# Transformer layer: normalised latent decayed attention, then routed top-two expert feed-forward

A Trainium2 kernel in raw Bass, and a series of changes to it. Each change is traced through the code, then its result is given.

The kernel runs four stages in turn: `prologue`, `attention`, `router` and `experts`, each with its own instruction stream per engine inside `nc.Block()`. The prologue loads eight blocks of 512 tokens, normalises them, transposes them into `xT` through PSUM banks 4 and 5, and forms the V values in banks 6 and 7. The router projects the attention output, normalises it, adds the input, normalises the sum, builds logits in bank 0 and picks two experts per token, and the last stage applies the shared and routed experts. Inside a block, work on different engines is ordered by explicit semaphores; in the router many start at `PRIME`, and the local `wait` adds `PRIME` to its count. Counts quoted for that `wait` leave the prime out unless stated.

## The inputs

The reference program's inputs, by name, type and shape:

~~~text
L0_attn_x: float32 [2, 2048, 256]
L0_attn_W_q: float32 [256, 256]
L0_attn_W_k: float32 [256, 256]
L0_attn_W_v: float32 [256, 256]
L0_attn_W_o: float32 [256, 256]
L0_attn_W_down_kv: float32 [256, 64]
L0_attn_W_up_k: float32 [64, 256]
L0_attn_W_up_v: float32 [64, 256]
L0_ffn_router_w: float32 [256, 16]
L0_ffn_wg_r: float32 [16, 256, 64]
L0_ffn_wu_r: float32 [16, 256, 64]
L0_ffn_wd_r: float32 [16, 64, 256]
L0_ffn_wg_s: float32 [2, 256, 128]
L0_ffn_wu_s: float32 [2, 256, 128]
L0_ffn_wd_s: float32 [2, 128, 256]
~~~

## The kernel

This version passes the check below. Parts that the changes do not touch are left out, as marked.

~~~python
import numpy as np
import concourse.bass as bass
from concourse import mybir
from contextlib import ExitStack
F32 = mybir.dt.float32
U32 = mybir.dt.uint32
I32 = mybir.dt.int32
BF16 = mybir.dt.bfloat16
ALU = mybir.AluOpType
ACT = mybir.ActivationFunctionType
AX = mybir.AxisListType
P = 128
B, S, D = 2, 2048, 256
T = B * S
H, HD = 16, 16
LAT = 64
DECAY = 0.01
KD = D // P
STRIP = 32
KT = S // P
CH = 512
QC = S // CH
CT = CH // P
NB = T // CH
NE, MR = 16, 64
NSH, MS = 2, 128
HT = (NSH * MS + NE * MR) // P
EPT = P // MR
LN_EPS = 1e-5
TOP_EPS = 1e-9
SAFE = 60.0
PRIME = 2
def emit(nc, io):
    ctx = ExitStack()
    with ctx:
        sb = lambda n, s, d=F32: ctx.enter_context(nc.sbuf_tensor(n, s, d))
        sem = lambda n: ctx.enter_context(nc.semaphore(n))
        ident = sb("ident", [P, P])
        small = sb("small", [P, 1152])
        xT = sb("xT", [P, KD, T])
        V_all = sb("V_all", [P, B * H, KT, HD])
        decay = sb("decay", [P, 2, S])
        w_qk = sb("w_qk", [P, 2, KD, D])
        w_unit = sb("w_unit", [P, 2, KD, P])
        stack = sb("stack", [P, 2, 4, S], BF16)
        part = sb("part", [P, 2, 2, 3, CH], BF16)
        work = sb("work", [P, 13312])
        ps = ctx.enter_context(nc.psum_tensor("ps", [P, 8, CH], F32))
        dram = lambda n, s: nc.dram_tensor(n, s, F32, kind="Internal").ap()
        attn_dram = dram("attn_dram", [T, D])
        parts_dram = nc.dram_tensor("parts_dram", [4, 3, B * H, HD, S], BF16, kind="Internal").ap()
        common = dict(nc=nc, io=io, sb=sb, sem=sem, ident=ident, xT=xT, V_all=V_all, decay=decay, small=small,
                      w_qk=w_qk, w_unit=w_unit, stack=stack, part=part, work=work, ps=ps,
                      attn_dram=attn_dram, parts_dram=parts_dram)
        prologue(**common)
        attention(**common)
        router(**common)
        experts(**common)
def carve(t, at, *shape):
    n = int(np.prod(shape))
    v = t[:, at:at + n]
    names = "abcd"[:len(shape)]
    if len(shape) > 1:
        v = v.rearrange(f"p ({' '.join(names)}) -> p {' '.join(names)}", **{k: s for k, s in zip(names[1:], shape[1:])})
    return v
def prologue(nc, io, sem, ident, xT, V_all, decay, small, w_qk, work, ps, **_):
    w_k = carve(work, 0, KD, D)
    w_v = carve(work, 512, KD, D)
    w_q = carve(work, 1024, KD, D)
    w_kv = carve(work, 1536, KD, D)
    w_kvT = carve(work, 2048, KD, D)
    w_dn = carve(work, 2560, KD, LAT)
    w_uk = carve(work, 2688, D)
    w_uv = carve(work, 2944, D)
    w_cT = carve(work, 3200, D)
    w_veff = carve(work, 3456, KD, D)
    xin = carve(work, 4096, 4, CT, D)
    xn = carve(work, 8192, 2, CT, D)
    bn = carve(small, 0, NB, CT, 6)
    mv = carve(small, 192, NB, CT, 2)
    ve = carve(small, 256, NB, CT)
    rs = carve(small, 288, NB, CT)
    mhalf = carve(small, 320, CT)
    ident_in, w_in, dec_in = sem("ident_in"), sem("w_in"), sem("dec_in")
    dec_ones = sem("dec_ones")
    x_in = [sem(f"x_in{i}") for i in range(4)]
    kv_sum, kvT_ps, kvT_sb = sem("kv_sum"), sem("kvT_ps"), sem("kvT_sb")
    cT_ps, cT_sb, eff_ps, eff_sb = sem("cT_ps"), sem("cT_sb"), sem("eff_ps"), sem("eff_sb")
    stats, aggr, var_eps, rstd, xn_ready = sem("stats"), sem("aggr"), sem("var_eps"), sem("rstd"), sem("xn_ready")
    half_set, xT_ps, xT_sb, v_ps, v_sb = sem("half_set"), sem("xT_ps"), sem("xT_sb"), sem("v_ps"), sem("v_sb")
    x_dram = io["L0_attn_x"].rearrange("b s d -> (b s) d").rearrange("(n j p) d -> n p j d", j=CT, p=P)
    rows = lambda w: w.rearrange("(k p) n -> p k n", p=P)
    with nc.Block() as block:
        @block.sync
        def _(sp):
            sp.dma_start(ident[:, :], io["c_ident"]).then_inc(ident_in, 16)
            for dst, name in ((w_k, "L0_attn_W_k"), (w_v, "L0_attn_W_v"), (w_dn, "L0_attn_W_down_kv"), (w_q, "L0_attn_W_q")):
                sp.dma_start(dst, rows(io[name])).then_inc(w_in, 16)
            sp.dma_start(w_uk[0:LAT], io["L0_attn_W_up_k"]).then_inc(w_in, 16)
            sp.dma_start(w_uv[0:LAT], io["L0_attn_W_up_v"]).then_inc(w_in, 16)
            for n in range(NB):
                if n >= 4:
                    sp.wait_ge(xn_ready, n - 3)
                sp.dma_start(xin[:, n % 4], x_dram[n]).then_inc(x_in[n % 4], 16)
            for r in range(P // STRIP):
                for sign in range(2):
                    sp.dma_start(decay[STRIP * r:STRIP * (r + 1), sign, :], io["c_decay"][sign]).then_inc(dec_in, 16)
            sp.wait_ge(w_in, 6 * 16)
            sp.wait_ge(dec_in, 8 * 16)
        @block.gpsimd
        def _(pool):
            nc.gpsimd.memset(mhalf, -0.5).then_inc(half_set, 1)
            pool.wait_ge(half_set, 1)
            for n in range(NB):
                pool.wait_ge(var_eps, n + 1)
                nc.gpsimd.tensor_tensor(rs[:, n], ve[:, n], mhalf, ALU.pow).then_inc(rstd, 1)
        @block.vector
        def _(dve):
            def normalise(n):
                dve.wait_ge(rstd, n + 1)
                if n >= 2:
                    dve.wait_ge(xT_ps, 2 * (n - 1))
                for j in range(CT):
                    i = nc.vector.tensor_scalar(xn[:, n % 2, j], xin[:, n % 4, j], mv[:, n, j, 0:1],
                                                rs[:, n, j:j + 1], ALU.subtract, ALU.mult)
                i.then_inc(xn_ready, 1)
            dve.wait_ge(w_in, 6 * 16)
            nc.vector.tensor_tensor(w_kv, w_k, w_v, ALU.add).then_inc(kv_sum, 1)
            nc.vector.tensor_copy(w_qk[:, 0], w_q)
            for n in range(NB):
                dve.wait_ge(x_in[n % 4], 16 * (n // 4 + 1))
                for j in range(CT):
                    i = nc.vector.bn_stats(bn[:, n, j], xin[:, n % 4, j])
                i.then_inc(stats, 1)
                dve.wait_ge(stats, n + 1)
                for j in range(CT):
                    i = nc.vector.bn_aggr(mv[:, n, j], bn[:, n, j])
                i.then_inc(aggr, 1)
                dve.wait_ge(aggr, n + 1)
                nc.vector.tensor_scalar(ve[:, n], mv[:, n, :, 1], LN_EPS, None, ALU.add).then_inc(var_eps, 1)
                if n == 1:
                    dve.wait_ge(eff_ps, 1)
                    nc.vector.tensor_copy(w_qk[:, 1], ps[:, 2, :].rearrange("p (k n) -> p k n", k=KD))
                    nc.vector.tensor_copy(w_veff, ps[:, 3, :].rearrange("p (k n) -> p k n", k=KD)).then_inc(eff_sb, 1)
                if n >= 1:
                    normalise(n - 1)
            normalise(NB - 1)
        @block.tensor
        def _(pe):
            pe.wait_ge(ident_in, 16)
            pe.wait_ge(kv_sum, 1)
            for k in range(KD):
                for i in range(KD):
                    m = nc.tensor.transpose(ps[:, 0, k * D + i * P:k * D + (i + 1) * P], w_kv[:, i, k * P:(k + 1) * P], ident[:, :])
            m.then_inc(kvT_ps, 1)
            pe.wait_ge(kvT_sb, 1)
            for k in range(KD):
                m = nc.tensor.matmul(ps[0:LAT, 1, 0:D], w_dn[:, k], w_kvT[:, k], start=k == 0, stop=k == KD - 1)
            m.then_inc(cT_ps, 1)
            pe.wait_ge(cT_sb, 1)
            for bank, up in ((2, w_uk), (3, w_uv)):
                for k in range(KD):
                    m = nc.tensor.matmul(ps[:, bank, k * D:(k + 1) * D], w_cT[0:LAT, k * P:(k + 1) * P], up[0:LAT], start=True, stop=True)
            m.then_inc(eff_ps, 1)
            for n in range(NB):
                pe.wait_ge(xn_ready, n + 1)
                if n >= 1:
                    pe.wait_ge(xT_sb, 2 * n)
                for k in range(KD):
                    for j in range(CT):
                        m = nc.tensor.transpose(ps[:, 4 + k, j * P:(j + 1) * P], xn[:, n % 2, j, k * P:(k + 1) * P], ident[:, :])
                    m.then_inc(xT_ps, 1)
                if n == 0:
                    pe.wait_ge(eff_sb, 1)
                pe.wait_ge(xT_sb, 2 * n + 2)
                for j in range(CT):
                    if j % 2 == 0 and n >= 1:
                        pe.wait_ge(v_sb, 2 * (n - 1) + j // 2 + 1)
                    for k in range(KD):
                        at = (n * CT + j) * P
                        m = nc.tensor.matmul(ps[:, 6 + j // 2, (j % 2) * D:(j % 2 + 1) * D], xT[:, k, at:at + P],
                                             w_veff[:, k], start=k == 0, stop=k == KD - 1)
                    if j % 2:
                        m.then_inc(v_ps, 1)
        @block.scalar
        def _(act):
            act.wait_ge(kvT_ps, 1)
            nc.scalar.copy(w_kvT, ps[:, 0, :].rearrange("p (k n) -> p k n", k=KD)).then_inc(kvT_sb, 1)
            act.wait_ge(cT_ps, 1)
            nc.scalar.copy(w_cT[0:LAT], ps[0:LAT, 1, 0:D]).then_inc(cT_sb, 1)
            for n in range(NB):
                for k in range(KD):
                    act.wait_ge(xT_ps, 2 * n + k + 1)
                    nc.scalar.copy(xT[:, k, n * CH:(n + 1) * CH], ps[:, 4 + k, :]).then_inc(xT_sb, 1)
                for i in range(2):
                    act.wait_ge(v_ps, 2 * n + i + 1)
                    b, kt = divmod(n * CT + 2 * i, KT)
                    for j in range(2):
                        v = nc.scalar.copy(V_all[:, b * H:(b + 1) * H, kt + j], ps[:, 6 + i, j * D:(j + 1) * D].rearrange("p (h d) -> p h d", h=H))
                    v.then_inc(v_sb, 1)
def attention(nc, io, sb, sem, ident, xT, V_all, decay, small, w_qk, w_unit, stack, part, work, ps, attn_dram, parts_dram, **_):
# ... lines 202 to 221 left out
    QL, QU, KL, KU = range(4)
    ACC = 6
# ... lines 224 to 227 left out
    cst_in, vg_set, stack_set, mneg_set = sem("cst_in"), sem("vg_set"), sem("stack_set"), sem("mneg_set")
    wait = lambda eng, name, v: eng.wait_ge(s_[name], v + PRIME)
    prime = lambda eng, *ns: [eng.sem_inc(s_[n], PRIME) for n in ns]
    NSTEP = KT
    HALF = S // 2
    NHALF = 2 * NSTEP
    NPAIR = B * H // 2
    PPU = P // HD // 2
    ROWS = 6 * HD
    SCALE = 1.0 / D ** 0.5
    chunk = lambda c: slice(c * CH, (c + 1) * CH)
    def guarded(eng, slot, body, counts):
        eng.wait_ge(cst_in, 2 * 16)
        wait(eng, "flag", slot + 1)
        flag = eng.value_load(flags[0:1, slot:slot + 1] if isinstance(slot, int) else flags[0:1, bass.ds(slot, 1)], min_val=0, max_val=1)
        with eng.If(flag == 1):
# ... lines 244 to 265 left out
    def buffer_used(par, n, s):
        return n * NSTEP + (s - 1 if par == 0 and s < 2 else s - 2)
    def pairs(eng, pair):
        pair(0, True, True, False)
        with eng.Fori(1, NPAIR - PPU) as it:
# ... lines 271 to 274 left out
    with nc.Block() as block:
        @block.sync
        def _(sp):
            sp.dma_start(dmask, io["c_diag"][0]).then_inc(cst_in, 16)
            sp.dma_start(dmaskT, io["c_diag"][1]).then_inc(cst_in, 16)
            def load_stack(m, par):
                for kind in range(4):
                    for row, pt in enumerate((0, 0, 0, 1, 1, 2) if kind in (QL, QU) else (0, 1, 2, 0, 1, 0)):
                        src = parts_dram[kind, pt, bass.ds(m, 1)].rearrange("o d s -> (o d) s")
                        sp.dma_start(stack[row * HD:(row + 1) * HD, par, kind, :], src).then_inc(s_[f"stk{par}"], 16)
            def store_parts(unit, c, which, k):
                wait(sp, "prep_sb", k + 1)
                for a in range(2):
                    kind = 2 * which + a
                    dst = parts_dram[kind].rearrange("i h d s -> i (h d) s")
                    dst = dst[:, bass.ds(unit * P, P), bass.ds(c * CH, CH)].rearrange("i r s -> r i s")
                    sp.dma_start(dst, part[:, which, a]).then_inc(s_[f"out{which}"], 16)
            def store_att(it):
                wait(sp, "att_sb", 2 * it + 2)
                dst = attn_dram.rearrange("(b t p) (u d) -> b u p t d", b=B, p=P, d=2 * HD)
                sp.dma_start(dst[bass.ds(it // (H // 2), 1), bass.ds(it % (H // 2), 1)].rearrange("b u p t d -> p (b u t) d"), att).then_inc(s_["att_out"], 16)
            def shift_rows(m, par):
                wait(sp, "mx_link", 4 * (m + 1))
                for q in (QL, QU):
                    for i in range(3):
                        dst = stack[ROWS + i:ROWS + i + 1, par, q, :].rearrange("a (t p) -> a t p", p=P)
                        sp.dma_start(dst, mrow3[0:KT, i, :]).then_inc(s_["mx_rows"], 16)
            for c in range(QC):
                for which in range(2):
                    store_parts(0, c, which, 2 * c + which)
            for which in range(2):
                wait(sp, f"out{which}", 32 * QC)
            sp.wait_ge(stack_set, 4)
            load_stack(0, 0)
            guarded(sp, 0, lambda: shift_rows(0, 0), {"mx_rows": 6 * 16})
            def pair(it, prep, first, last):
                for par in range(2):
                    n = it * 2 + par
                    end = last and par
                    if not end:
                        wait(sp, "sc_ps", n * NHALF)
                        if not first:
                            for which in range(2):
                                wait(sp, f"out{which}", ((it + par) // PPU + 1) * (32 * QC))
                        load_stack(n + 1, 1 - par)
                    if par == 0 and not first:
# ... lines 321 to 330 left out
        def _(pool):
            prime(pool, "dg", "bd_all", "vg", "w", "att_out", "stk0", "stk1", "out0", "out1", "mx_rows")
            def values(m, par):
                nc.gpsimd.tensor_copy(Vg[:, par, :, 0:HD], V_all[:, bass.ds(m, 1)].rearrange("p o k d -> p (o k) d")).then_inc(s_["vg"], 1)
            def weights(half):
                nc.gpsimd.tensor_copy(w_unit[:, :, :, :], w_qk[:, :, :, bass.ds(half * P, P)]).then_inc(s_["w"], 1)
            weights(0)
            nc.gpsimd.memset(Vg, 0.0).then_inc(vg_set, 1)
            pool.wait_ge(vg_set, 1)
            nc.gpsimd.memset(Vg.rearrange("p a k c -> p (a k) c")[:, :, HD:HD + 1], 1.0).then_inc(vg_set, 1)
            pool.wait_ge(vg_set, 2)
            values(0, 0)
            def bounds(slot):
                wait(pool, "bd", slot + 1)
                nc.gpsimd.tensor_tensor(after_bd, bound[:, 0:1], bound[:, 1:2], ALU.mult)
                nc.gpsimd.partition_all_reduce(bound_all, bound, P, bass.bass_isa.ReduceOp.max).then_inc(s_["bd_all"], 1)
            def place_diagonal(n, par, kt):
                if kt == 0:
# ... lines 349 to 481 left out
        def _(pe):
            prime(pe, *"proj_ps sc_ps pv_done oT_ps d_ps mx_ps mxT_ps z_ps".split())
            def project(at, which, bank):
                for k in range(KD):
                    m = nc.tensor.matmul(ps[:, bank], w_unit[:, which, k], xT[:, k, at:at + CH] if isinstance(at, int) else xT[:, k, bass.ds(at, CH)],
                                         start=k == 0, stop=k == KD - 1)
                m.then_inc(s_["proj_ps"], 1)
# ... lines 489 to 502 left out
            def transposes(m, par):
                wait(pe, "o_sb", m + 1)
                for j in range(CT):
                    i = nc.tensor.transpose(ps[:, ACC + par, j * P:(j + 1) * P], O_sb[:, j * P:(j + 1) * P], ident[:, :])
                i.then_inc(s_["oT_ps"], 1)
# ... lines 508 to 513 left out
            def maxima(m, par, bank):
# ... lines 515 to 525 left out
                wait(pe, "mx_neg", m + 1)
                nc.tensor.transpose(ps[:, bank, 0:P], mneg, ident[:, :]).then_inc(s_["mxT_ps"], 1)
                wait(pe, "mx_link", 4 * m + 1)
                wait(pe, "mx_rows", (m + 1) * (6 * 16))
                for c in range(QC):
                    if c:
                        wait(pe, "z_add", m * QC + c)
                    nc.tensor.matmul(ps[:, bank], stack[ROWS:ROWS + 3, par, KL, 0:P], stack[ROWS:ROWS + 3, par, QL, chunk(c)],
                                     start=True, stop=True).then_inc(s_["z_ps"], 1)
            wait(pe, "w", 1)
            for k in range(2 * QC):
# ... lines 537 to 548 left out
            guarded(pe, 0, lambda: maxima(0, 0, ACC + 1), counts)
            def pair(it, prep, first, last):
                for par in range(2):
                    n = it * 2 + par
# ... lines 553 to 593 left out
        def _(act):
            prime(act, "exp_done", "dexp")
            def pair(it, prep, first, last):
                for par in range(2):
                    n = it * 2 + par
                    wait(act, "d_sb", (n + 1) * QC)
                    wait(act, "z_add", (n + 1) * QC)
                    nc.scalar.activation(diag_s[:, par], diag_s[:, par], ACT.Exp, scale=SCALE).then_inc(s_["dexp"], 1)
                    for s in range(NSTEP):
                        for half in range(2):
                            wait(act, "sc_ps", n * NHALF + 2 * s + half + 1)
                            if half == 0:
                                wait(act, "pv_done", buffer_used(par, n, s))
                            src = ps[:, half_of(s, half):half_of(s, half) + 2].rearrange("p a b -> p (a b)")
                            a, z = half * HALF, (half + 1) * HALF
                            own = s * P
                            parts = [(a, z)] if not a <= own < z else [x for x in ((a, own), (own + P, z)) if x[0] < x[1]]
                            for lo, hi in parts:
                                e = nc.scalar.activation(probs[:, probs_of(par, s), lo:hi], src[:, lo - a:hi - a], ACT.Exp, scale=SCALE)
                            e.then_inc(s_["exp_done"], 1)
            pairs(act, pair)
def comb_views(decay, w_unit):
    combT = decay[0:3 * NE].rearrange("p a t -> p (a t)").bitcast(BF16)[:, 0:T]
    sel = w_unit[0:3 * NE].rearrange("p a k n -> p (a k n)").bitcast(BF16).rearrange("p (h m) -> p h m", m=P)
    return combT, sel
def router(nc, io, sem, ident, xT, V_all, decay, small, w_qk, w_unit, stack, part, work, ps, attn_dram, **_):
    x1 = V_all[:, :, :, :].rearrange("p h k d -> p h (k d)")
    combT, sel = comb_views(decay, w_unit)
    NT = T // P
# ... lines 623 to 648 left out
    s_ = {n: sem("r_" + n) for n in names}
    wait = lambda eng, name, v: eng.wait_ge(s_[name], v + PRIME)
    prime = lambda eng, *ns: [eng.sem_inc(s_[n], PRIME) for n in ns]
    a_in, xr_in, c_in = [sem(f"a_in{i}") for i in range(2)], [sem(f"xr_in{i}") for i in range(2)], sem("c_in")
# ... lines 653 to 656 left out
    ffn_in = sem("ffn_in")
    a_dram = attn_dram.rearrange("(n j p) d -> p n j d", j=CT, p=P)
    x_dram = io["L0_attn_x"].rearrange("b s d -> (b s) d").rearrange("(n j p) d -> p n j d", j=CT, p=P)
    w_up, w_dn = ffn_weights(stack)
    w_o = w_qk[:, 0]
    y_of = lambda par, j: ps[:, 2 + 2 * par + j // 2, (j % 2) * D:(j % 2 + 1) * D]
    rows_of = lambda n: slice(n * CH, (n + 1) * CH) if isinstance(n, int) else bass.ds(n * CH, CH)
    def loop(eng, body):
        with eng.Fori(0, NB // 2) as i:
            for par in range(2):
                body(i * 2 + par, par, i)
    def skewed(eng, body):
        with eng.Fori(0, NB // 2 - 2) as i:
            for j in range(2):
                body(i * 2 + j + 1, 1 - j, 2)
        for n in range(NB - 3, NB + 1):
            body(n, n % 2, min(NB - 1 - n, 2))
    with nc.Block() as block:
        @block.sync
        def _(sp):
            sp.dma_start(at_in[:, 0], a_dram[:, 0]).then_inc(a_in[0], 16)
            sp.dma_start(w_o, io["L0_attn_W_o"].rearrange("(k p) n -> p k n", p=P)).then_inc(c_in, 16)
            sp.dma_start(x_in[:, 0], x_dram[:, 0]).then_inc(xr_in[0], 16)
            sp.dma_start(at_in[:, 1], a_dram[:, 1]).then_inc(a_in[1], 16)
            sp.dma_start(w_r, io["L0_ffn_router_w"].rearrange("(k p) n -> p k n", p=P)).then_inc(c_in, 16)
            sp.dma_start(iota, io["c_iota"]).then_inc(c_in, 16)
            sp.dma_start(sel_f, io["c_sel"]).then_inc(c_in, 16)
            sp.dma_start(x_in[:, 1], x_dram[:, 1]).then_inc(xr_in[1], 16)
            rows = lambda w: w.rearrange("(k p) m -> p k m", p=P)
            def reload(n, par):
                sp.wait_ge(aT_ps, n + 1)
                sp.dma_start(at_in[:, par], a_dram[:, bass.ds(n + 2, 1)].rearrange("p o j d -> p (o j) d")).then_inc(a_in[par], 16)
                sp.wait_ge(x1_sb, n + 1)
                sp.dma_start(x_in[:, par], x_dram[:, bass.ds(n + 2, 1)].rearrange("p o j d -> p (o j) d")).then_inc(xr_in[par], 16)
            def expert_weights(i, first, count):
                r, s = ("L0_ffn_wg_r", "L0_ffn_wu_r")[i], ("L0_ffn_wg_s", "L0_ffn_wu_s")[i]
                for e in range(first, first + count):
                    if e < NSH:
                        dst, src = w_up[:, i, :, e], io[s][e]
                    else:
                        e -= NSH
                        dst, src = w_up[:, i, :, NSH + e // EPT, (e % EPT) * MR:(e % EPT + 1) * MR], io[r][e]
                    sp.dma_start(dst, rows(src)).then_inc(ffn_in, 16)
            NW = NSH + NE
            reload(0, 0)
            expert_weights(0, 0, NW // 2)
            reload(1, 1)
            expert_weights(0, NW // 2, NW // 2)
            reload(2, 0)
            expert_weights(1, 0, NW // 2)
            reload(3, 1)
            expert_weights(1, NW // 2, NW // 2)
            reload(4, 0)
            reload(5, 1)
            sp.dma_start(w_dn[:, 0:NSH], io["L0_ffn_wd_s"].rearrange("e m d -> m e d")).then_inc(ffn_in, 16)
            sp.dma_start(w_dn[:, NSH:], io["L0_ffn_wd_r"].rearrange("(h e) m d -> (e m) h d", e=EPT)).then_inc(ffn_in, 16)
            sp.wait_ge(ffn_in, 16 * (2 * NW + 2))
        @block.gpsimd
        def _(pool):
            nc.gpsimd.memset(mhalf, -0.5).then_inc(pool_set, 1)
            nc.gpsimd.tensor_copy(ident_b, ident[:, :]).then_inc(pool_set, 1)
            pool.wait_ge(pool_set, 2)
            def body(n, par, i):
                pool.wait_ge(ve1, n + 1)
                nc.gpsimd.tensor_tensor(rstd1, var1, mhalf, ALU.pow).then_inc(rs1, 1)
                pool.wait_ge(ve2, n + 1)
                nc.gpsimd.tensor_tensor(rstd2, var2, mhalf, ALU.pow).then_inc(rs2, 1)
                pool.wait_ge(rs2, n + 1)
                nc.gpsimd.tensor_tensor(shift2, neg_mean, rstd2, ALU.mult).then_inc(sh2, 1)
            loop(pool, body)
            pool.wait_ge(c_in, 4 * 16)
            nc.gpsimd.tensor_copy(sel, sel_f).then_inc(pool_set, 1)
        @block.vector
        def _(dve):
            prime(dve, "y_used")
            LINKS = 5
            def body(n, par, i):
                count = [0]
                def link(ins):
                    count[0] += 1
                    ins.then_inc(dve_c, 1)
                    dve.wait_ge(dve_c, n * LINKS + count[0])
                dve.wait_ge(y_ps, n + 1)
                for j in range(CT):
                    i_ = nc.vector.bn_stats(bn1[:, j], y_of(par, j))
                link(i_)
                nc.vector.memset(var1, LN_EPS)
                for j in range(CT):
                    i_ = nc.vector.bn_aggr(mv1[:, j], bn1[:, j])
                link(i_)
                nc.vector.tensor_tensor(var1, var1, mv1[:, :, 1], ALU.add).then_inc(ve1, 1)
                dve.wait_ge(rs1, n + 1)
                for j in range(CT):
                    i_ = nc.vector.tensor_scalar(yn[:, j], y_of(par, j), mv1[:, j, 0:1], rstd1[:, j:j + 1], ALU.subtract, ALU.mult)
                i_.then_inc(s_["y_used"], 1)
                dve.wait_ge(xr_in[par], i * 16 + 16)
                wait(dve, "x1_used", n - 1)
                wait(dve, "y_used", n + 1)
                nc.vector.tensor_tensor(x1b[:, par], yn, x_in[:, par], ALU.add).then_inc(x1_sb, 1)
                dve.wait_ge(x1_sb, n + 1)
                for j in range(CT):
                    i_ = nc.vector.bn_stats(bn2[:, j], x1b[:, par, j])
                link(i_)
                if i is not None:
                    wait(dve, "x1_used", n)
                nc.vector.memset(var2, LN_EPS)
                for j in range(CT):
                    i_ = nc.vector.bn_aggr(mv2[:, j], bn2[:, j])
                link(i_)
                nc.vector.tensor_scalar(neg_mean, mv2[:, :, 0], -1.0, None, ALU.mult)
                link(nc.vector.tensor_tensor(var2, var2, mv2[:, :, 1], ALU.add))
                dve.sem_inc(ve2, 1)
                assert count[0] == LINKS, count
            loop(dve, body)
            done = [0]
            def step(ins):
                done[0] += 1
                ins.then_inc(top_c, 1)
                dve.wait_ge(top_c, done[0])
            bc = lambda v, w: v.unsqueeze(2).to_broadcast([P, NT, w])
            dve.wait_ge(c_in, 4 * 16)
            wait(dve, "lg_sb", NB)
            step(nc.vector.tensor_reduce(lmax, lg, AX.X, ALU.max))
            nc.vector.tensor_tensor(lg, lg, bc(lmax, NE), ALU.subtract).then_inc(lsub_sb, 1)
            dve.wait_ge(ex_sb, 1)
            nc.vector.tensor_reduce(zsum, ex, AX.X, ALU.add)
            for t in range(NT):
                i_ = nc.vector.max(top[:, t], ex[:, t])
            step(i_)
            nc.vector.scalar_tensor_tensor(den, zsum, TOP_EPS, top[:, :, 0], ALU.mult, ALU.add)
            for t in range(NT):
                i_ = nc.vector.max_index(idx[:, t], top[:, t], ex[:, t])
            step(i_)
            nc.vector.tensor_copy(idxf, idx)
            step(nc.vector.tensor_tensor(den, den, top[:, :, 1], ALU.add))
            nc.vector.tensor_tensor(first, iota.unsqueeze(1).to_broadcast([P, NT, NE]), bc(idxf[:, :, 0], NE), ALU.is_equal)
            nc.vector.tensor_tensor(comb, iota.unsqueeze(1).to_broadcast([P, NT, NE]), bc(idxf[:, :, 1], NE), ALU.is_equal)
            step(nc.vector.reciprocal(den, den))
            step(nc.vector.tensor_tensor(wts, top[:, :, 0:2], bc(den, 2), ALU.mult))
            nc.vector.tensor_tensor(first, first, bc(wts[:, :, 0], NE), ALU.mult)
            step(nc.vector.tensor_tensor(comb, comb, bc(wts[:, :, 1], NE), ALU.mult))
            step(nc.vector.tensor_tensor(comb, comb, first, ALU.add))
            step(nc.vector.tensor_copy(comb3[:, :, 0:NE], comb))
            step(nc.vector.tensor_tensor(comb, comb, comb3[:, :, 0:NE], ALU.subtract))
            step(nc.vector.tensor_copy(comb3[:, :, NE:2 * NE], comb))
            nc.vector.tensor_tensor(comb3[:, :, 2 * NE:], comb, comb3[:, :, NE:2 * NE], ALU.subtract).then_inc(comb_sb, 1)
            for n in range(0, NB, 2):
                dve.wait_ge(comb_ps, n + 1)
                nc.vector.tensor_copy(combT[:, n * CH:(n + 1) * CH], ps[0:3 * NE, n]).then_inc(comb_out, 1)
        @block.tensor
        def _(pe):
            prime(pe, "x2_ps", "lg_ps")
            def transpose_att(n, par, i, lg):
                pe.wait_ge(a_in[par], i * 16 + 16)
                if lg:
                    wait(pe, "lg_sb", n - 3)
                for k in range(KD):
                    for j in range(CT):
                        m = nc.tensor.transpose(ps[:, k, j * P:(j + 1) * P], at_in[:, par, j, k * P:(k + 1) * P], ident[:, :])
                m.then_inc(aT_ps, 1)
            def project(n, par):
                wait(pe, "aT_sb", 2 * n + 2)
                wait(pe, "y_used", n - 1)
                for j in range(CT):
                    for k in range(KD):
                        m = nc.tensor.matmul(y_of(par, j), aT[:, k, j * P:(j + 1) * P], w_o[:, k], start=k == 0, stop=k == KD - 1)
                m.then_inc(y_ps, 1)
            def transpose_normed(n):
                pe.wait_ge(xn_sb, n + 1)
                wait(pe, "x2_sb", 2 * n)
                for k in range(KD):
                    for j in range(CT):
                        m = nc.tensor.transpose(ps[:, 6 + k, j * P:(j + 1) * P], xn[:, j, k * P:(k + 1) * P], ident[:, :])
                m.then_inc(s_["x2_ps"], 1)
            def logits(n, copied):
                wait(pe, "x2_sb", 2 * n + 2)
                wait(pe, "aT_sb", copied)
                for j in range(CT):
                    for k in range(KD):
                        m = nc.tensor.matmul(ps[:, 0, j * NE:(j + 1) * NE], x2s[:, k, j * P:(j + 1) * P], w_r[:, k],
                                             start=k == 0, stop=k == KD - 1)
                m.then_inc(s_["lg_ps"], 1)
            pe.wait_ge(c_in, 4 * 16)
            transpose_att(0, 0, 0, False)
            project(0, 0)
            transpose_att(1, 1, 0, False)
            project(1, 1)
            transpose_att(2, 0, 1, False)
            def body(n, par, ahead):
                if ahead > 0:
                    project(n + 1, 1 - par)
                if ahead > 1:
                    transpose_att(n + 2, par, (n + 2 - par) // 2, True)
                transpose_normed(n - 1)
                logits(n - 1, 2 * n + 6 if ahead > 1 else 2 * NB)
            skewed(pe, body)
            pe.wait_ge(pool_set, 2)
            pe.wait_ge(comb_sb, 1)
            wait(pe, "lg_sb", NB)
            for n in range(NB):
                for j in range(CT):
                    m = nc.tensor.matmul(ps[0:3 * NE, n, j * P:(j + 1) * P], comb3[:, n * CT + j], ident_b, start=True, stop=True)
                m.then_inc(comb_ps, 1)
        @block.scalar
        def _(act):
            prime(act, "aT_sb", "x2_sb", "lg_sb", "x1_used")
            def copy_att(n):
                act.wait_ge(aT_ps, n + 1)
                for k in range(KD):
                    nc.scalar.copy(aT[:, k], ps[:, k]).then_inc(s_["aT_sb"], 1)
            def second_norm(n, par):
                act.wait_ge(sh2, n + 1)
                wait(act, "x2_ps", n)
                for j in range(CT):
                    i_ = nc.scalar.activation(xn[:, j], x1b[:, par, j], ACT.Identity, bias=shift2[:, j:j + 1], scale=rstd2[:, j:j + 1])
                i_.then_inc(xn_sb, 1)
                at = slice(n * CT, (n + 1) * CT) if isinstance(n, int) else bass.ds(n * CT, CT)
                nc.scalar.copy(x1[:, at, :], x1b[:, par]).then_inc(s_["x1_used"], 1)
            def copy_normed(n):
                wait(act, "x2_ps", n + 1)
                wait(act, "lg_ps", n)
                for k in range(KD):
                    nc.scalar.copy(x2s[:, k], ps[:, 6 + k])
                    nc.scalar.copy(xT[:, k, rows_of(n)], ps[:, 6 + k]).then_inc(s_["x2_sb"], 1)
            def copy_logits(n):
                wait(act, "lg_ps", n + 1)
                at = slice(n * CT, (n + 1) * CT) if isinstance(n, int) else bass.ds(n * CT, CT)
                nc.scalar.copy(lg[:, at, :], ps[:, 0, 0:CT * NE].rearrange("p (j e) -> p j e", j=CT)).then_inc(s_["lg_sb"], 1)
            for n in range(3):
                copy_att(n)
            def body(n, par, ahead):
                if ahead > 1:
                    copy_att(n + 2)
                second_norm(n - 1, 1 - par)
                copy_normed(n - 1)
                copy_logits(n - 1)
            skewed(act, body)
            act.wait_ge(lsub_sb, 1)
            nc.scalar.activation(ex, lg, ACT.Exp).then_inc(ex_sb, 1)
            for n in range(1, NB, 2):
                act.wait_ge(comb_ps, n + 1)
                nc.scalar.copy(combT[:, n * CH:(n + 1) * CH], ps[0:3 * NE, n]).then_inc(comb_out, 1)
def ffn_weights(stack):
    big = stack[:, :, :, :].rearrange("p a b s -> p (a b s)").bitcast(F32)
    n = 2 * KD * HT * P
    w_up = big[:, 0:n].rearrange("p (i k h m) -> p i k h m", i=2, k=KD, h=HT)
    w_dn = big[:, n:n + HT * D].rearrange("p (h d) -> p h d", h=HT)
    return w_up, w_dn
def experts(nc, io, sem, xT, V_all, decay, small, w_unit, part, stack, work, ps, **_):
    x1 = V_all[:, :, :, :].rearrange("p h k d -> p h (k d)")
# ... lines 907 to 923 left out
    NR = HT - NSH
    def loop(eng, body):
        with eng.Fori(0, NB // 2) as i:
            for par in range(2):
                body(i * 2 + par, par, i)
    with nc.Block() as block:
        @block.sync
        def _(sp):
            def body(n, par, i):
                sp.wait_ge(fres, n + 1)
                sp.dma_start(out_dram[:, bass.ds(n, 1)].rearrange("p o j d -> p (o j) d"), res[:, par]).then_inc(out_done[par], 16)
            loop(sp, body)
            for par in range(2):
                sp.wait_ge(out_done[par], 16 * NB // 2 + PRIME)
        @block.gpsimd
        def _(pool):
            for par in range(2):
                pool.sem_inc(out_done[par], PRIME)
            nc.gpsimd.memset(mhalf, -0.5).then_inc(half3, 1)
            pool.wait_ge(half3, 1)
            def body(n, par, i):
                pool.wait_ge(fve, n + 1)
                nc.gpsimd.tensor_tensor(rs, ve, mhalf, ALU.pow).then_inc(frs, 1)
            loop(pool, body)
        @block.scalar
        def _(act):
            act.sem_inc(gate_sb, PRIME)
            def body(n, par, i):
                for h in range(HT):
                    act.wait_ge(g_ps, n * HT + h + 1)
                    if h >= 2:
                        act.wait_ge(hu_sb, n * HT + h - 1 + PRIME)
                    else:
                        act.wait_ge(hu_sb, n * HT + PRIME)
                    nc.scalar.activation(gate[:, h % 2], ps[:, h % 2], ACT.Silu).then_inc(gate_sb, 1)
            loop(act, body)
        @block.tensor
        def _(pe):
            pe.sem_inc(dn_ps, PRIME)
            def body(n, par, i):
                for h in range(HT):
                    x = lambda k: xT[:, k, bass.ds(n * CH, CH)]
                    if h >= 2:
                        pe.wait_ge(gate_sb, n * HT + h - 1 + PRIME)
                    else:
                        pe.wait_ge(gate_sb, n * HT + PRIME)
                    for k in range(KD):
                        m = nc.tensor.matmul(ps[:, h % 2], w_up[:, 0, k, h], x(k), start=k == 0, stop=k == KD - 1)
                    m.then_inc(g_ps, 1)
                    if h >= 2:
                        pe.wait_ge(hu_sb, n * HT + h - 1 + PRIME)
                    else:
                        pe.wait_ge(hu_sb, n * HT + PRIME)
                    if h >= NSH:
                        pe.wait_ge(h_sb, n * NR + max(h - NSH - 1, 0) + PRIME)
                    for k in range(KD):
                        m = nc.tensor.matmul(ps[:, 2 + h % 2], w_up[:, 1, k, h], x(k), start=k == 0, stop=k == KD - 1)
                    m.then_inc(u_ps, 1)
                    if h >= NSH:
                        e = h - NSH
                        nc.tensor.matmul(ps[:, 4 + h % 2], sel[:, e], combT[:, bass.ds(n * CH, CH)], start=True, stop=True).then_inc(c_ps, 1)
                pe.wait_ge(h_sb, (n + 1) * NR + PRIME)
                pe.wait_ge(hu_sb, (n + 1) * HT + PRIME)
                pe.wait_ge(fzn, n + PRIME)
                for j in range(CT):
                    for h in range(HT):
                        m = nc.tensor.matmul(ps[:, 6 + j // 2, (j % 2) * D:(j % 2 + 1) * D], hid[:, par, h, j * P:(j + 1) * P], w_dn[:, h],
                                             start=h == 0, stop=h == HT - 1)
                m.then_inc(dn_ps, 1)
            loop(pe, body)
        @block.vector
        def _(dve):
            for own in (hu_sb, h_sb, fzn):
                dve.sem_inc(own, PRIME)
            def body(n, par, i):
                dve.wait_ge(dn_ps, n + PRIME)
                for h in range(HT):
                    dve.wait_ge(u_ps, n * HT + h + 1)
                    dve.wait_ge(gate_sb, n * HT + h + 1 + PRIME)
                    nc.vector.tensor_tensor(hid[:, par, h], gate[:, h % 2], ps[:, 2 + h % 2], ALU.mult).then_inc(hu_sb, 1)
                    if h >= NSH:
                        dve.wait_ge(c_ps, n * NR + h - NSH + 1)
                        dve.wait_ge(hu_sb, n * HT + h + 1 + PRIME)
                        nc.vector.tensor_tensor(hid[:, par, h], hid[:, par, h], ps[:, 4 + h % 2], ALU.mult).then_inc(h_sb, 1)
                y = lambda j: ps[:, 6 + j // 2, (j % 2) * D:(j % 2 + 1) * D]
                dve.wait_ge(dn_ps, n + 1 + PRIME)
                for j in range(CT):
                    i_ = nc.vector.bn_stats(bn[:, j], y(j))
                i_.then_inc(fchain, 1)
                dve.wait_ge(fchain, n * 2 + 1)
                nc.vector.memset(ve, LN_EPS)
                for j in range(CT):
                    i_ = nc.vector.bn_aggr(mv[:, j], bn[:, j])
                i_.then_inc(fchain, 1)
                dve.wait_ge(fchain, n * 2 + 2)
                nc.vector.tensor_tensor(ve, ve, mv[:, :, 1], ALU.add).then_inc(fve, 1)
                dve.wait_ge(frs, n + 1)
                for j in range(CT):
                    i_ = nc.vector.tensor_scalar(zn[:, j], y(j), mv[:, j, 0:1], rs[:, j:j + 1], ALU.subtract, ALU.mult)
                i_.then_inc(fzn, 1)
                dve.wait_ge(fzn, n + 1 + PRIME)
                dve.wait_ge(out_done[par], i * 16 + PRIME)
                nc.vector.tensor_tensor(res[:, par], zn, x1[:, bass.ds(n * CT, CT), :], ALU.add).then_inc(fres, 1)
            loop(dve, body)
_INS = ["L0_attn_x", "L0_attn_W_q", "L0_attn_W_k", "L0_attn_W_v", "L0_attn_W_o", "L0_attn_W_down_kv", "L0_attn_W_up_k",
        "L0_attn_W_up_v", "L0_ffn_router_w", "L0_ffn_wg_r", "L0_ffn_wu_r", "L0_ffn_wd_r", "L0_ffn_wg_s", "L0_ffn_wu_s",
        "L0_ffn_wd_s"]
def constants():
# ... lines 1032 to 1038 left out
    out = {"c_ident": np.eye(P), "c_decay": decay, "c_diag": np.stack([diag, diag.T]), "c_sel": np.tile(sel, (3, 1, 1)),
           "c_iota": np.tile(np.arange(NE), (P, 1))}
    return {k: np.ascontiguousarray(v, dtype=np.float32) for k, v in out.items()}
def kernel(**inputs):
# ... lines 1043 to 1048 left out
    for name, a in [(n, _np.ascontiguousarray(inputs[n])) for n in _INS] + list(constants().items()):
        arrays[f"in_{name}"] = a
        io[name] = nc.dram_tensor(f"in_{name}", a.shape, _mybir.dt.from_np(a.dtype), kind="ExternalInput").ap()
    io["out"] = nc.dram_tensor("out_0", (B, S, D), _mybir.dt.float32, kind="ExternalOutput").ap()
# ... lines 1053 to 1056 left out
~~~

## The check

Each version is built for the chip and then run in the instruction-level simulator with its race detector on. The run must end, and the outputs must be finite and agree with the reference within bounds. A version can fail by a data race (a PSUM bank conflict among them), a semaphore race, a deadlock, NaN or inf, wrong values, a read of memory that it has not written, or a refusal by the build. The simulator fills memory that was never written with NaN and refuses most reads of bytes that still belong to an earlier tile.

## Change 1, to the kernel above

~~~diff
--- before.py
+++ after.py
@@ -666,11 +666,10 @@
             for par in range(2):
                 body(i * 2 + par, par, i)
     def skewed(eng, body):
-        with eng.Fori(0, NB // 2 - 2) as i:
+        with eng.Fori(0, NB // 2 - 1) as i:
             for j in range(2):
-                body(i * 2 + j + 1, 1 - j, 2)
-        for n in range(NB - 3, NB + 1):
-            body(n, n % 2, min(NB - 1 - n, 2))
+                body(i * 2 + j + 1, 1 - j, False)
+        body(NB - 1, 1, True)
     with nc.Block() as block:
         @block.sync
         def _(sp):
@@ -783,9 +782,9 @@
             for t in range(NT):
                 i_ = nc.vector.max(top[:, t], ex[:, t])
             step(i_)
-            nc.vector.scalar_tensor_tensor(den, zsum, TOP_EPS, top[:, :, 0], ALU.mult, ALU.add)
             for t in range(NT):
                 i_ = nc.vector.max_index(idx[:, t], top[:, t], ex[:, t])
+            nc.vector.scalar_tensor_tensor(den, zsum, TOP_EPS, top[:, :, 0], ALU.mult, ALU.add)
             step(i_)
             nc.vector.tensor_copy(idxf, idx)
             step(nc.vector.tensor_tensor(den, den, top[:, :, 1], ALU.add))
@@ -806,10 +805,9 @@
         @block.tensor
         def _(pe):
             prime(pe, "x2_ps", "lg_ps")
-            def transpose_att(n, par, i, lg):
+            def transpose_att(n, par, i):
                 pe.wait_ge(a_in[par], i * 16 + 16)
-                if lg:
-                    wait(pe, "lg_sb", n - 3)
+                wait(pe, "lg_sb", n - 2)
                 for k in range(KD):
                     for j in range(CT):
                         m = nc.tensor.transpose(ps[:, k, j * P:(j + 1) * P], at_in[:, par, j, k * P:(k + 1) * P], ident[:, :])
@@ -837,19 +835,18 @@
                                              start=k == 0, stop=k == KD - 1)
                 m.then_inc(s_["lg_ps"], 1)
             pe.wait_ge(c_in, 4 * 16)
-            transpose_att(0, 0, 0, False)
+            transpose_att(0, 0, 0)
             project(0, 0)
-            transpose_att(1, 1, 0, False)
-            project(1, 1)
-            transpose_att(2, 0, 1, False)
-            def body(n, par, ahead):
-                if ahead > 0:
-                    project(n + 1, 1 - par)
-                if ahead > 1:
-                    transpose_att(n + 2, par, (n + 2 - par) // 2, True)
+            transpose_att(1, 1, 0)
+            def body(n, par, last):
+                project(n, par)
+                if not last:
+                    transpose_att(n + 1, 1 - par, (n + 1 - (1 - par)) // 2)
                 transpose_normed(n - 1)
-                logits(n - 1, 2 * n + 6 if ahead > 1 else 2 * NB)
+                logits(n - 1, 2 * NB if last else 2 * n + 4)
             skewed(pe, body)
+            transpose_normed(NB - 1)
+            logits(NB - 1, 2 * NB)
             pe.wait_ge(pool_set, 2)
             pe.wait_ge(comb_sb, 1)
             wait(pe, "lg_sb", NB)
@@ -882,15 +879,18 @@
                 wait(act, "lg_ps", n + 1)
                 at = slice(n * CT, (n + 1) * CT) if isinstance(n, int) else bass.ds(n * CT, CT)
                 nc.scalar.copy(lg[:, at, :], ps[:, 0, 0:CT * NE].rearrange("p (j e) -> p j e", j=CT)).then_inc(s_["lg_sb"], 1)
-            for n in range(3):
-                copy_att(n)
-            def body(n, par, ahead):
-                if ahead > 1:
-                    copy_att(n + 2)
+            copy_att(0)
+            copy_att(1)
+            def body(n, par, last):
                 second_norm(n - 1, 1 - par)
+                if not last:
+                    copy_att(n + 1)
                 copy_normed(n - 1)
                 copy_logits(n - 1)
             skewed(act, body)
+            second_norm(NB - 1, 1)
+            copy_normed(NB - 1)
+            copy_logits(NB - 1)
             act.wait_ge(lsub_sb, 1)
             nc.scalar.activation(ex, lg, ACT.Exp).then_inc(ex_sb, 1)
             for n in range(1, NB, 2):
~~~

The router's tensor and scalar streams run attention transposes and copies one block ahead, with the last normalisation, copies and logits after the loop, and the `scalar_tensor_tensor` writing `den` moves below the `max_index` loop. Two things are to be checked: whether `transpose_att` and `logits` write `ps` bank 0 only after its earlier contents are copied, and whether `den` is completely written before the following `tensor_tensor` reads it.

In `body(n, par, last)` the tensor engine writes bank 0 twice: the transposes of block n + 1, then the logits of block n - 1. The transposes stand behind `project(n, par)`, which waits for `aT_sb` at 2n + 2, and their own `lg_sb` wait asks for n - 1 copied logits, blocks 0 to n - 2. `logits` waits for 2n + 4 attention copies, two for each of blocks 0 to n + 1. For blocks 6 and 7 it waits on `copy_normed` of its own block, which ScalarE's strict FIFO places behind the preceding `copy_logits`. Bank 0 is safe.

At `step(i_)`, `i_` is the 32nd `max_index`, so `top_c` reaches 3 when that instruction completes. The `scalar_tensor_tensor` writing `den` is issued after it and carries no increment. `tensor_copy(idxf, idx)` follows, then the `tensor_tensor` that reads `den`, with no wait covering its write. That is a data race on `den`. The Trainium skill (VectorE: DVE Perf Modes) reports that one intervening vector instruction removes the stale read on a chip; the check's detector still asks for a wait.

Verdict: it fails with a data race.

Result: the version failed with a data race.

~~~text
RaceCondition: Single-core race (core 0)
READ(small) without proper synchronization with prior op WRITE(small) which is DVE instruction #904, but this READ is only synchronized with DVE instructions through #903.
Prior Instruction I-10610 : DVE TensorScalarPtr out=[dt.float32@small_set+176:[[1152, 128], [1, 32]]] in=[dt.float32@small_set+144:[[1152, 128], [1, 32]], 0.000000001, dt.float32@part_set+2304:[[3072, 128], [8, 32]]] op0=AluOpType.mult reverse0=False op1=AluOpType.add reverse1=False apply_transpose=False is_tensor_scalar_addr=False is_scalar_tensor_tensor=True is_tensor_tensor_scan=False negate_second_output=False 
[cut]
~~~

## Change 2, to the kernel above

~~~diff
--- before.py
+++ after.py
@@ -891,6 +891,9 @@
                 copy_normed(n - 1)
                 copy_logits(n - 1)
             skewed(act, body)
+            second_norm(NB - 1, 1)
+            copy_normed(NB - 1)
+            copy_logits(NB - 1)
             act.wait_ge(lsub_sb, 1)
             nc.scalar.activation(ex, lg, ACT.Exp).then_inc(ex_sb, 1)
             for n in range(1, NB, 2):
~~~

After `skewed(act, body)` in the router, the scalar engine now also calls `second_norm`, `copy_normed` and `copy_logits` for block `NB - 1`. Two things are to be checked: whether `xn`, `x2s` and `ps` banks 0, 6 and 7 are free and hold the expected block when these calls touch them, and whether every write to `lg` is ordered against the vector work released by `lg_sb` at `NB`.

`skewed` ends with `for n in range(NB - 3, NB + 1):`, so `body(8, 0, -1)` already runs `second_norm(7, 1)`, `copy_normed(7)` and `copy_logits(7)`; the new calls repeat block 7. Those earlier calls waited for `x2_ps` at 8 and `lg_ps` at 8, so the transposes reading `xn` and the matmuls reading `x2s` are finished. Banks 0, 6 and 7 are rewritten behind `pe.wait_ge(comb_sb, 1)`, which depends on `ex_sb`, and the scalar engine raises that after the new calls. All of them still hold block 7.

`lg_sb` starts at 2 and eight `copy_logits` calls bring it to 10. `wait(dve, "lg_sb", NB)` needs 10, so the eighth copy releases `tensor_reduce(lmax, lg, AX.X, ALU.max)`. The ninth copy writes `lg[:, 28:32]` behind `lg_ps` at 8 alone, and `act.wait_ge(lsub_sb, 1)` comes after it. The copy can overwrite rows while the reduce reads them: a data race on `lg`. It is equally unordered against the in-place subtraction, but that is issued behind the reduce's `step`, so the reduce is met first.

Verdict: it fails with a data race.

Result: the version failed with a data race.

~~~text
RaceCondition: Single-core race (core 0)
WRITE(work) without proper synchronization with prior op READ(work) which is DVE instruction #837, but this WRITE is only synchronized with DVE instructions through #836.
Prior Instruction I-10540 : DVE TensorReduce wait:S[r_lg_sb]>=10 out=[dt.float32@small_set+112:[[1152, 128], [1, 32]]] in=[dt.float32@work_set+10272:[[13312, 128], [16, 32], [1, 16]]] op=AluOpType.max axis=AxisListType.X  update:S[top_c]++1
Current Instruction I-11174 : ACT TensorCopy wait:S[r_lg_ps]>=10 out=[dt.float32@work_set+10720:[[13312, 128], [1, 64]]] in=[dt.float32@ps_set:[[4096, 128], [1, 64]]]  update:S[r_lg_sb]++1
~~~

## Change 3, to the kernel above

~~~diff
--- before.py
+++ after.py
@@ -162,7 +162,7 @@
                 for k in range(KD):
                     m = nc.tensor.matmul(ps[:, bank, k * D:(k + 1) * D], w_cT[0:LAT, k * P:(k + 1) * P], up[0:LAT], start=True, stop=True)
             m.then_inc(eff_ps, 1)
-            for n in range(NB):
+            def transposes(n):
                 pe.wait_ge(xn_ready, n + 1)
                 if n >= 1:
                     pe.wait_ge(xT_sb, 2 * n)
@@ -170,12 +170,16 @@
                     for j in range(CT):
                         m = nc.tensor.transpose(ps[:, 4 + k, j * P:(j + 1) * P], xn[:, n % 2, j, k * P:(k + 1) * P], ident[:, :])
                     m.then_inc(xT_ps, 1)
+            transposes(0)
+            for n in range(NB):
                 if n == 0:
                     pe.wait_ge(eff_sb, 1)
                 pe.wait_ge(xT_sb, 2 * n + 2)
                 for j in range(CT):
                     if j % 2 == 0 and n >= 1:
                         pe.wait_ge(v_sb, 2 * (n - 1) + j // 2 + 1)
+                    if j == 2 and n < NB - 1:
+                        transposes(n + 1)
                     for k in range(KD):
                         at = (n * CT + j) * P
                         m = nc.tensor.matmul(ps[:, 6 + j // 2, (j % 2) * D:(j % 2 + 1) * D], xT[:, k, at:at + P],
~~~

In the prologue, the tensor engine's transposes become a function, called for block 0 before the loop and for block `n + 1` between the two halves of block `n`'s V matmuls. Two things are to be checked: whether `ps` banks 4 and 5 are drained under `xT_sb` before `transposes(n + 1)` writes them, and whether its `xn_ready` wait can be met without block `n`'s remaining V matmuls.

The scalar engine copies banks 4 and 5 of each block into `xT`, raising `xT_sb` once per bank, so blocks 0 to n account for 2n + 2. Called with n + 1, `transposes` executes `pe.wait_ge(xT_sb, 2 * n)` on its own argument, which is 2n + 2. Both banks of block n have therefore been copied before they are rewritten. The V matmuls around the call use banks 6 and 7, and the accumulation over `k` for `j` equal to 1 is closed before the call, so no group is split.

The `xn_ready` wait asks for n + 2, which `normalise(n + 1)` supplies. That function waits for `rstd` at n + 2 and, from block 2 on, for `xT_ps` at 2n, the two increments of each of blocks 0 to n - 1, already issued. `rstd` follows `var_eps`, and the load of block n + 2, from block 4 on, waits for `xn_ready` at n - 1. None of these counts includes `v_ps` for block n's second half. The tensor engine then runs `j` 2 and 3, the scalar engine copies bank 7 and next drains block n + 1, so no circle closes.

Verdict: it passes the check.

Result: the version passed the check.
